# A change to a kernel

A Trainium2 kernel in raw Bass. Each change is traced through the code before it is run; then its result is given, and at the end why.

## The inputs

From the reference program:

~~~python
kernel_name = 'mk_conv_seq_d4_conv_nhwc768_r2_ee526c'
~~~

The reference program's inputs, by name, type and shape:

~~~text
x: float32 [2, 64, 64, 384]
L0_conv_w1: float32 [2, 8, 48, 48]
L0_conv_b1: float32 [2, 8, 48]
L0_conv_w2: float32 [2, 8, 48, 48]
L0_conv_b2: float32 [2, 8, 48]
L1_conv_ln1_g: float32 [384]
L1_conv_ln1_b: float32 [384]
L1_conv_ln2_g: float32 [384]
L1_conv_ln2_b: float32 [384]
L1_conv_w1: float32 [2, 8, 48, 48]
L1_conv_b1: float32 [2, 8, 48]
L1_conv_w2: float32 [2, 8, 48, 48]
L1_conv_b2: float32 [2, 8, 48]
L1_conv_mlp_w1: float32 [384, 1536]
L1_conv_mlp_b1: float32 [1536]
L1_conv_mlp_w2: float32 [1536, 384]
L1_conv_mlp_b2: float32 [384]
L2_conv_w1r: float32 [48, 48]
L2_conv_w1i: float32 [48, 48]
L2_conv_b1: float32 [48, 2]
L2_conv_w2r: float32 [48, 48]
L2_conv_w2i: float32 [48, 48]
L2_conv_b2: float32 [48, 2]
L3_conv_w1: float32 [8, 48, 48, 2]
L3_conv_b1: float32 [8, 48, 2]
L3_conv_w2: float32 [8, 48, 48, 2]
L3_conv_b2: float32 [8, 48, 2]
~~~

## The kernel

This version passes the check below. Parts that the changes do not touch are left out, as marked.

~~~python
from contextlib import ExitStack
import concourse.bass as bass
from concourse import mybir
ALU = mybir.AluOpType
ACT = mybir.ActivationFunctionType
F32 = mybir.dt.float32
F32R = mybir.dt.float32r
P = 128
BATCH, SIDE, CHANNELS = 2, 64, 384
BLOCKS, BLOCK = 8, 48
PAIR = 2 * BLOCK
PAIRS = CHANNELS // PAIR
HALF = SIDE // 2
HIDDEN = 4 * CHANNELS
KC, HC = CHANNELS // P, HIDDEN // P
# ... lines 16 to 18 left out
WPART = 2 * CHANNELS
WPARTS = KC * HIDDEN // WPART
# ... lines 21 to 24 left out
LAYERS = 4
SPAN = BATCH * HALF
CHAN = 8
# ... lines 28 to 45 stand in the diff
W_COLS = BIAS + 1
MINUS = ROWS
READY_SECOND = MINUS + BLOCK
READY_BIAS = READY_SECOND + PAIR
W_ALL = READY_BIAS + 1
W_STEPS = 6
class Layer:
    def __init__(self, index, kh, forward, inverse, act, shrink, norm):
        self.index, self.kh, self.forward, self.inverse = index, kh, forward, inverse
# ... lines 55 to 68 stand in the diff
        return slot, C_D2A if slot < BATCH else C_D2
LAYER = [Layer(0, SIDE, 1.0, 1.0 / SIDE, ACT.Relu, True, False),
         Layer(1, HALF, 1.0 / SIDE, 1.0, ACT.Gelu, False, True),
         Layer(2, SIDE, 1.0 / SIDE, 1.0, ACT.Relu, True, False),
         Layer(3, SIDE, 1.0 / SIDE, 1.0, ACT.Relu, True, False)]
SEGMENTS = [(0, BLOCKS), (BLOCKS, 2 * BLOCKS), (2 * BLOCKS, 4 * BLOCKS)]
UNITS = LAYERS * PAIRS
def layer_of(g):
    return LAYER[g // BLOCKS]
def groups_before(g):
    return sum(LAYER[n // BLOCKS].n for n in range(g))
GROUPS = [(g, t) for g in range(LAYERS * BLOCKS) for t in range(LAYER[g // BLOCKS].n)]
def spread_of(count):
# ... lines 82 to 109 stand in the diff
    return sum(TWINS * (2 if leads(n) else 4) for n in range(g)) + k * (2 if leads(g) else 4)
def z_shared_before(g, k=0):
    return sum(2 * TWINS for n in range(g) if leads(n)) + (2 * k if leads(g) else 0)
# ... lines 113 to 124 left out
def build(nc, x, consts, spectral, lncols, ln1, cols, w1, w2, b2, out):
    with ExitStack() as ctx:
        def sb(name, shape):
            return ctx.enter_context(nc.sbuf_tensor(name, shape, F32))
        def sbr(name, shape):
            return ctx.enter_context(nc.sbuf_tensor(name, shape, F32R))
        def sem(name):
            return ctx.enter_context(nc.semaphore(name))
        after = [nc.dram_tensor(f"after_{n}", (BATCH, SIDE * SIDE, CHANNELS), F32).ap() for n in range(4)]
        layer_in = [x, after[0], after[2], after[3]]
        layer_out = [after[0], after[1], after[3], out]
        const = sb("const", [P, C_COLS])
        lnrow = sb("lnrow", [P, 2, CHANNELS])
        colp = sb("colp", [P, HC + 2 * KC])
        stat = sb("stat", [P, 4, 6])
        mv = sb("mv", [P, SIDE, 2])
        rstd = sb("rstd", [P, SIDE])
        shift = sb("shift", [P, SIDE])
        lncol = sb("lncol", [P, 2, BLOCKS])
# ... lines 144 to 149 stand in the diff
        xs = [sb("xs0", [P, SIDE, PAIR])]
        with ExitStack() as scope:
            def sb(name, shape, dtype=F32):
                return scope.enter_context(nc.sbuf_tensor(name, shape, dtype))
            xs.extend([sb("xs1", [P, SIDE, PAIR]), sb("xs2", [P, SIDE, PAIR])])
            with nc.sbuf_tensor("wraw", [P, WPART], F32) as wraw:
                pass
# ... lines 157 to 167 stand in the diff
            def sb(name, shape, dtype=F32):
                return scope.enter_context(nc.sbuf_tensor(name, shape, dtype))
            om = sb("om", [P, 2, 4, CHANNELS])
# ... lines 171 to 185 left out
            gl = sb("gl", [P, 4, TOKENS], F32R)
            xh = sb("xh", [P, 2, 4, CHANNELS])
            mth[0] = sb("mth0", [P, KC, TOKENS], F32R)
# ... lines 189 to 197 stand in the diff
        x_loaded = [sem(f"x_loaded{n}") for n in range(3)]
        stored = [sem(f"stored{n}") for n in range(3)]
        x_first = sem("x_first")
        w_loaded, w_ready = [sem("w_loaded0"), sem("w_loaded1")], sem("w_ready")
        f1_done, f2_done, m1_done, m2_done = sem("f1_done"), sem("f2_done"), sem("m1_done"), sem("m2_done")
# ... lines 203 to 209 stand in the diff
        xt_ready = sem("xt_ready")
        st_done, mv_ready, rs_step, rstd_ready = sem("st_done"), sem("mv_ready"), sem("rs_step"), sem("rstd_ready")
        wpart_loaded, wpart_high = sem("wpart_loaded"), sem("wpart_high")
        w1_loaded, w1_low = sem("w1_loaded"), sem("w1_low")
        w2_loaded, w2_high, w2_low = sem("w2_loaded"), sem("w2_high"), sem("w2_low")
        m_loaded = [sem("m_loaded0"), sem("m_loaded1")]
        m_stored = [sem("m_stored0"), sem("m_stored1")]
        st2_done, mv2_ready, rs2_step, rstd2_ready = sem("st2_done"), sem("mv2_ready"), sem("rs2_step"), sem("rstd2_ready")
        xh_ready, skip_ready = sem("xh_ready"), sem("skip_ready")
        head_copied, tail_copied = sem("head_copied"), sem("tail_copied")
        turned, mt_ready, mt_high, mt_low = sem("turned"), sem("mt_ready"), sem("mt_high"), sem("mt_low")
        mm1_done, g_ready, g_high, g_low = sem("mm1_done"), sem("g_ready"), sem("g_high"), sem("g_low")
        mm2_done, om_ready = sem("mm2_done"), sem("om_ready")
        def basis(col, width=P):
            return const[:, col:col + width]
# ... lines 225 to 236 stand in the diff
            data = ps[j * SIDE:(j + 1) * SIDE, banks[0]:banks[1] + 1, :]
            return (to.rearrange("p (k b) c -> p k b c", b=BATCH),
                    data.rearrange("p b (c a k) -> p a k b c", a=2, k=HALF)[:, a])
# ... lines 240 to 244 left out
        block = ctx.enter_context(nc.Block())
        @block.sync
        def _(sp):
# ... lines 248 to 355 left out
        def _(pe):
            def f1(g, k):
                L = layer_of(g)
                chunk = CHUNKS * g + 2 * k + 1
                if L.norm and g == BLOCKS:
                    pe.wait_ge(rows_ready, SIDE)
                elif L.norm:
                    pe.wait_ge(xn_ready, chunk - CHUNKS * (BLOCKS + 1) + 1)
                else:
                    pe.wait_ge(xt_ready, chunk + 1 - (CHUNKS * BLOCKS if L.index > 1 else 0))
                free = z_before(g, k - 1 if leads(g) and k == TWINS - 1 else k)
                shared = z_shared_before(g, k - 1 if k == TWINS - 1 else 0)
                if free:
                    pe.wait_ge(z_ready, free)
                if shared:
                    pe.wait_ge(z_shared, shared)
# ... lines 372 to 377 stand in the diff
                        rows = slice(b * SIDE, (b + 1) * SIDE)
                        for j in range(2):
                            mm = pe.matmul(ps[j * SIDE:(j + 1) * SIDE, banks[b], c * SPAN:(c + 1) * SPAN],
                                           xn[rows, slot, first + j, :], const[rows, C_D1:C_D1 + SPAN],
                                           start=True, stop=True)
                mm.then_inc(f1_done, 1)
            def f2(g, t):
                L = layer_of(g)
                if t == 0:
                    pe.wait_ge(z_ready, z_before(g + 1))
                    if leads(g):
                        pe.wait_ge(z_shared, z_shared_before(g + 1))
                    if g == 0:
                        pe.wait_ge(s_second, 16)
                        pe.wait_ge(gap_clear, 1)
                start, size = L.groups[t]
                for n in range(size):
                    slot, col = L.column(start + n)
                    for a in range(2):
                        mm = pe.matmul(ps[a * SIDE:a * SIDE + BLOCK, F2_BANK, n * L.kh:(n + 1) * L.kh],
                                       z[:, g % 2, slot, :], basis(col + a * SIDE, L.kh), start=True, stop=True)
                mm.then_inc(f2_done, 1)
            def m1(g, t):
                L = layer_of(g)
# ... lines 402 to 407 left out
                for rows in (slice(0, SIDE), slice(SIDE, ROWS)):
                    mm = pe.matmul(ps[rows, M1_BANK, 0:width], w[unit % 2][0:MIX, g % 2, rows],
                                   zf[0:MIX, n % 2, 0:width], start=True, stop=True)
                mm.then_inc(m1_done, 1)
            def m2(g, t):
                L = layer_of(g)
                n = groups_before(g) + t
                pe.wait_ge(h_ready, n + 1)
                if n >= 2:
                    pe.wait_ge(u_ready, spread_of(n - 1))
                bank = M2_BANKS[n % 2]
# ... lines 419 to 424 stand in the diff
                        mm = pe.matmul(ps[b * SIDE:(b + 1) * SIDE, bank, p * PAIR:(p + 1) * PAIR],
                                       h[0:ROWS, n % 2, c * SIDE:(c + 1) * SIDE],
                                       mix[0:ROWS, g % 2, col:col + PAIR], start=True, stop=True)
                    mm.then_inc(m2_done, 1)
# ... lines 429 to 431 left out
                for q in range(size // BATCH):
                    for a in range(2):
                        col = READY_SECOND + a * BLOCK
                        mm = pe.matmul(ps[a * SIDE:(a + 1) * SIDE, bank, q * BLOCK:(q + 1) * BLOCK],
# ... lines 436 to 442 stand in the diff
                    if g == 0:
                        pe.wait_ge(s_const, 16)
# ... lines 445 to 473 stand in the diff
                    f1(first, k)
                for g in range(first, last):
                    L = layer_of(g)
                    for t in range(L.n):
                        if t:
# ... lines 479 to 521 stand in the diff
                if k >= 2:
                    pe.wait_ge(mt_ready, KC * r + k - 1 + i * (2 * KC))
                for j in range(4):
                    mm = pe.transpose(ps[:, TURN_BANKS[k % 2], j * P:(j + 1) * P],
                                      xh[:, r, j, k * P:(k + 1) * P], ident)
                mm.then_inc(turned, 1)
            def token_mlp():
                def first(r, i, n):
# ... lines 530 to 535 left out
                    for k in range(KC):
                        at = slice(k * HIDDEN + n * P, k * HIDDEN + (n + 1) * P)
                        for m, (a, b) in enumerate([(w1h, mth), (w1h, mtl), (w1l, mth)]):
                            mm = pe.matmul(ps[:, MM1_BANKS[n % 2], :], a[:, at], b[r][:, k, :],
                                           start=k == 0 and m == 0, stop=k == KC - 1 and m == 2)
                    mm.then_inc(mm1_done, 1)
                def second(r, i, n):
# ... lines 543 to 548 left out
                    for j in range(4):
                        part = slice(j * P, (j + 1) * P)
# ... lines 551 to 576 left out
        def _(act):
            def f1(g, k, pieces):
                act.wait_ge(f1_done, TWINS * g + k + 1)
                banks = LEAD_BANKS[k] if leads(g) else F1_BANKS
                for j, a in pieces:
                    to, data = spectrum_piece(g, k, j, a, banks)
                    act.activation(to, data, ACT.Copy, scale=layer_of(g).forward).then_inc(z_ready, 1)
# ... lines 584 to 591 left out
            def f2(g, t):
                L = layer_of(g)
                n = groups_before(g) + t
                act.wait_ge(f2_done, n + 1)
                width = L.groups[t][1] * L.kh
                to, data = zf[0:MIX, n % 2, 0:width], ps[0:MIX, F2_BANK, 0:width]
                if not L.norm:
                    act.activation(to, data, ACT.Copy).then_inc(zf_ready, 1)
                    return
                block = g - BLOCKS
                if g == BLOCKS and t == 0:
                    act.wait_ge(s_wts, 48)
                    act.wait_ge(col_ready, 1)
                done = act.activation(to, data, ACT.Identity, scale=lncol[0:MIX, 0, block:block + 1])
                if t:
                    done.then_inc(zf_ready, 1)
                else:
                    done.then_inc(zf_part, 1)
                    act.wait_ge(zf_part, block + 1)
                    step = slice(0, BATCH * L.kh, L.kh)
                    act.activation(zf[0:BLOCK, n % 2, step], ps[0:BLOCK, F2_BANK, step], ACT.Identity,
                                   scale=lncol[0:BLOCK, 0, block:block + 1],
                                   bias=lncol[0:BLOCK, 1, block:block + 1]).then_inc(zf_ready, 1)
            def m1(g, t):
                L = layer_of(g)
# ... lines 617 to 621 left out
            def m2(g, t):
                L = layer_of(g)
                act.wait_ge(m2_done, groups_before(g) + t + 1)
                bank = M2_BANKS[(groups_before(g) + t) % 2]
# ... lines 626 to 641 stand in the diff
            def spectral(first, last):
                if LAYER[first // BLOCKS].norm:
                    for r in range(SIDE):
# ... lines 645 to 647 left out
                for g in range(first, last):
                    L = layer_of(g)
                    for t in range(L.n):
                        late = at_slot(L.f1_at, t - 1) if g + 1 < last else []
# ... lines 652 to 657 stand in the diff
                            m1(g, t - 1)
# ... lines 659 to 682 stand in the diff
                            m2(g - 1, L.n - 1)
                        if g == 1 and 1 <= t <= WPARTS:
                            split(t - 1)
                g = last - 1
                m1(g, layer_of(g).n - 1)
# ... lines 688 to 694 stand in the diff
                act.wait_ge(turned, KC * r + k + 1 + i * (2 * KC))
                act.activation(mt[:, k, :], ps[:, TURN_BANKS[k % 2], :], ACT.Identity,
                               scale=colp[:, HC + k:HC + k + 1],
                               bias=colp[:, HC + KC + k:HC + KC + k + 1]).then_inc(mt_ready, 1)
            def token_mlp():
                def first(r, i, n):
# ... lines 701 to 705 left out
                    act.activation(gh[:, n % 4, :], g[:, n % 2, :], ACT.Copy).then_inc(g_high, 1)
# ... lines 707 to 711 left out
                def body(i, last):
                    tile(0, i, (1, i))
                    tile(1, i, None if last else (0, i + 1))
# ... lines 715 to 721 stand in the diff
                for n in range(HC // 2):
                    split_second(n)
# ... lines 724 to 736 left out
        def _(dve):
            def f1(g, k):
                dve.wait_ge(f1_done, TWINS * g + k + 1)
                for j, a in PIECES[2:4]:
                    to, data = spectrum_piece(g, k, j, a, LEAD_BANKS[k])
                    dve.tensor_scalar(to, data, layer_of(g).forward, None, ALU.mult).then_inc(z_shared, 1)
            def m2(g, t):
                L = layer_of(g)
                dve.wait_ge(m2_done, groups_before(g) + t + 1)
# ... lines 746 to 751 stand in the diff
                        dve.wait_ge(u_ready, spread_of(groups_before(g) + t))
                    dve.tensor_scalar(part, data, LAMBDA, -LAMBDA, ALU.min, ALU.max).then_inc(clamped, 1)
# ... lines 754 to 799 stand in the diff
                if n == CHUNKS:
                    dve.wait_ge(mv_ready, SIDE)
                    dve.wait_ge(rstd_ready, ROWCHUNKS)
                    dve.wait_ge(x_loaded[buffer_of(unit)], LOADS * (uses_before(unit) + 1))
                if k == 0 and g % 2 == 0:
                    dve.wait_ge(x_loaded[buffer_of(unit)], LOADS * (uses_before(unit) + 1))
                dve.wait_ge(sum_ready, n - RING + 1)
                to = xn[:, n % RING]
                mean = mv[:, :, 0].unsqueeze(1).to_broadcast([P, CHAN, SIDE])
                dve.tensor_tensor(to, channels(g, k), mean, ALU.subtract).then_inc(centred, 1)
                dve.wait_ge(centred, n - CHUNKS + 1)
                dve.tensor_tensor(to, to, rstd[:, :].unsqueeze(1).to_broadcast([P, CHAN, SIDE]),
                                  ALU.mult).then_inc(xn_ready, 1)
            def split_first(n):
# ... lines 814 to 818 left out
                dve.tensor_tensor(low, raw, high, ALU.subtract).then_inc(w1_low, 1)
            def spectral(first, last):
                norm = LAYER[first // BLOCKS].norm
                for k in range(TWINS):
                    f1(first, k)
                if norm:
                    for n in range(CHUNKS, CHUNKS + AHEAD):
                        centre(n)
# ... lines 827 to 861 stand in the diff
                    normalise(0, 0)
            def statistics(r, i):
                dve.wait_ge(m_loaded[r], 16 * BATCH + i * (16 * BATCH))
                for j in range(4):
                    dve.bn_stats(stat[:, j, :], xm[:, r, j, :]).then_inc(st2_done, 1)
                dve.wait_ge(st2_done, 4 * (r + 1) + i * 8)
                dve.tensor_copy(counts[:, :], stat[:, :, 0])
                for j in range(4):
                    dve.bn_aggr(mv2[:, r, j, :], stat[:, j, :]).then_inc(mv2_ready, 1)
# ... lines 871 to 927 left out
        def _(pool):
# ... lines 929 to 1009 left out
                    if g == 1:
                        weights(1)
# ... lines 1012 to 1020 stand in the diff
            spectral(*SEGMENTS[1])
            weights(2 * PAIRS + 1)
# ... lines 1023 to 1025 left out
def host_constants():
    import numpy as np
    n, f = np.arange(SIDE), 2 * np.pi / SIDE
    half = np.arange(HALF)
    col = np.stack([np.cos(f * np.outer(n, half)), -np.sin(f * np.outer(n, half))], 1)
    col[:, 1, 0] = (-1.0) ** n
# ... lines 1032 to 1039 stand in the diff
    d2a, d2b = np.block([[c, -s], [o, o]]), np.block([[o, o], [c, -s]])
    d5 = np.block([[c, s], [-s, c]])
    d5h = np.concatenate([d5[0:HALF], d5[SIDE:SIDE + HALF], np.zeros((SIDE, P))], 0)
# ... lines 1043 to 1049 left out
def pack_spectral(w1, b1, w2, b2, one):
    import numpy as np
    t = np.zeros((BLOCKS, P, W_COLS), np.float32)
    for row in range(2):
        rows = slice(row * SIDE, row * SIDE + BLOCK)
        for to in range(2):
# ... lines 1056 to 1064 left out
    for row in range(2):
# ... lines 1066 to 1103 left out
~~~

## The check

Each version is built for the chip and then run in the instruction-level simulator with its race detector on. The run must end, and the outputs must be finite and agree with the reference within bounds. A version can fail by a data race, a semaphore race, a deadlock, NaN or inf, wrong values, a read of memory that it has not written, or a refusal by the build. The simulator fills memory that was never written with NaN and refuses most reads of bytes that still belong to an earlier tile.

## Change 1, to the kernel above

~~~diff
--- before.py
+++ after.py
@@ -28,18 +28,22 @@
 CHUNKS = BLOCK // CHAN
 TWINS = CHUNKS // 2
 PIECES = ((0, 0), (0, 1), (1, 1), (1, 0))
+BURST_ROWS, BURST_PART = 32, 16
+BURSTS = SIDE // BURST_ROWS
 ROWCHUNK = 8
 ROWCHUNKS = SIDE // ROWCHUNK
 PARTS = 4
 PART_ROWS = SIDE // PARTS
 COLS = 8
 RING = CHUNKS
-AHEAD = 3
+AHEAD = 2
 STATS = PAIRS + 1
 SIGNS = 5
 C_D1 = 0
 C_D2, C_D2A, C_D2B, C_SIGN = [SPAN + P * n for n in range(4)]
-C_ID, C_D5, C_D5H, C_D6, C_COLS = [C_SIGN + SIGNS + P * n for n in range(5)]
+C_ID, C_D5, C_D5H, C_D6 = [C_SIGN + SIGNS + P * n for n in range(4)]
+C_COLS = C_D6 + 2 * SIDE
+TWO = BLOCK // 2
 ROWS = ONE_ROW + 1
 MIX = SIDE + BLOCK
 SECOND, BIAS = ROWS, ROWS + PAIR
@@ -55,14 +59,14 @@
         self.act, self.shrink, self.norm = act, shrink, norm
         self.full = kh == SIDE
         self.spread = 2 * BATCH if self.full else BATCH
-        self.first_rows = 1 if self.full else 0
+        self.first_burst = 1 if self.full else 0
         sizes = [6, 8, 8, 8, 8, 8, 8, 6, 6] if self.full else [16] * 4
         starts = [sum(sizes[:n]) for n in range(len(sizes))]
         self.groups = list(zip(starts, sizes))
         self.n = len(sizes)
-        self.f1_at = [0, 3, 6] if self.full else [0, 1, 2]
-        self.centre_at = [0, 0, 1, 2, 2, 3]
-        self.f5_at = [2, 3, 4, 5, 6, 7] if self.full else [1, 1, 2, 2, 3, 3]
+        self.f1_at = [2, 4, 6] if self.full else [1, 2, 3]
+        self.centre_at = [0, 1, 1, 2, 3, 3]
+        self.f5_at = [2, 3, 4, 5, 6, 6] if self.full else [1, 1, 2, 2, 3, 3]
     def column(self, slot):
         if slot >= SPAN:
             return slot - SPAN, C_D2B
@@ -82,28 +86,21 @@
     return sum(layer_of(g).spread for g, _ in GROUPS[:count])
 def imag_of(count):
     return sum(BATCH for g, _ in GROUPS[:count] if layer_of(g).norm)
-def drains(g, k):
-    last = [b for _, b in SEGMENTS if g < b][0]
-    return g == last - 1 or g == last - 2 and k >= layer_of(g).first_rows
-ROW_CHUNKS = [(g, k) for g in range(LAYERS * BLOCKS) for k in range(ROWCHUNKS)]
-def row_bank(g, k):
-    return 1 if drains(g, k) and k % 2 else 0
-def rows_to_clear(g, k):
-    n = ROWCHUNKS * g + k
-    earlier = [m for m in range(n) if row_bank(*ROW_CHUNKS[m]) == row_bank(g, k)]
-    return earlier[-1] + 1 if earlier else 0
+def segment_of(g):
+    return [segment for segment in SEGMENTS if segment[0] <= g][-1]
+def full_before(g):
+    return sum(layer_of(n).full for n in range(g))
 def shrunk_before(g):
     return sum(LAYER[n // BLOCKS].n for n in range(g) if LAYER[n // BLOCKS].shrink)
 def buffer_of(unit):
     return unit % 3 if unit < 2 * PAIRS else (unit - 2 * PAIRS) % 3
 def uses_before(unit):
     return sum(buffer_of(n) == buffer_of(unit) for n in range(unit))
-def rows_at(g, t):
+def bursts_at(g, t):
     if not layer_of(g).full:
-        return [(g - 2, 2 * t), (g - 2, 2 * t + 1)]
-    if t == layer_of(g).n - 1:
-        return [(g - 1, 0)]
-    return [(g - 2, t + 1)] if t < ROWCHUNKS - 1 else []
+        return [(g - 2, r) for r in range(BURSTS)] if t == 0 else []
+    return {1: [(g - 2, 1)], layer_of(g).n - 1: [(g - 1, 0)]}.get(t, [])
+STATS_AT = {0: (0, 1), 2: (2,), 3: (3,), 4: (4,), 5: (5,), 6: (6,), 7: (7,)}
 def leads(g):
     return any(g == first for first, _ in SEGMENTS)
 def z_before(g, k=0):
@@ -144,6 +141,7 @@
         mv2 = sb("mv2", [P, 2, 4, 2])
         rstd2 = sb("rstd2", [P, 2, 4])
         power = sb("power", [P, 1])
+        turned_last = sb("turned_last", [P, 2, BLOCK])
         eps = sb("eps", [P, 1])
         counts = sb("counts", [P, 4])
         w1h = sbr("w1h", [P, KC * HIDDEN])
@@ -157,11 +155,12 @@
             st = sb("st", [P, SIDE, STATS, 6])
             xn = sb("xn", [P, RING, CHAN, SIDE])
             z = sb("z", [P, 2, SPAN, BLOCK])
-            u = sb("u", [P, 2, BLOCK, SPAN + BATCH])
+            u = sb("u", [P, 2, BATCH, TWO, 2, HALF])
+            last = sb("last", [P, 2, BATCH, BLOCK])
             zf = sb("zf", [P, 2, COLS * SIDE])
             h = sb("h", [P, 2, COLS * SIDE])
             clamp = sb("clamp", [P, COLS * BLOCK])
-            v = sb("v", [P, 2, SIDE, BLOCK])
+            v = sb("v", [P, 2, BATCH, SIDE, TWO])
             wstage = sb("wstage", [P, 2, 2, W_COLS])
             w = [sb(f"w{n}", [P, 2, W_ALL]) for n in range(2)]
         with ExitStack() as scope:
@@ -189,9 +188,9 @@
             mtl[0] = sb("mtl0", [P, KC, TOKENS], F32R)
             gh = sb("gh", [P, 4, TOKENS], F32R)
         ps = ctx.enter_context(nc.psum_tensor("ps", [P, 8, 512], F32))
-        F1_BANKS, M2_BANKS, F6_BANKS = (0, 1), (4, 7), (6, 0)
-        F2_BANK, M1_BANK, F5_BANK = 2, 3, 5
-        LAST_BANKS = (F5_BANK, M1_BANK)
+        F1_BANKS, M2_BANKS, F5_BANKS = (0, 1), (4, 7), (5, 6)
+        F2_BANK, M1_BANK = 2, 3
+        BURST_BANKS, LAST_BURST_BANKS = (*F1_BANKS, *F5_BANKS), (M1_BANK, *M2_BANKS, F1_BANKS[0])
         LEAD_BANKS = (F1_BANKS, (6, 7), F1_BANKS)
         TURN_BANKS, MM1_BANKS, MM2_BANKS = (6, 7), (4, 5), (0, 1, 2, 3)
         s_first, s_second, s_const, s_wts = sem("s_first"), sem("s_second"), sem("s_const"), sem("s_wts")
@@ -203,7 +202,8 @@
         f5_done, f6_done = sem("f5_done"), sem("f6_done")
         z_ready, zf_ready, h_ready = sem("z_ready"), sem("zf_ready"), sem("h_ready")
         clamped, u_ready, v_ready = sem("clamped"), sem("u_ready"), sem("v_ready")
-        res_ready, gap_clear, u_clear = sem("res_ready"), sem("gap_clear"), sem("u_clear")
+        res_ready, gap_clear = sem("res_ready"), sem("gap_clear")
+        last_ready, last_done, last_kept, v_whole = sem("last_ready"), sem("last_done"), sem("last_kept"), sem("v_whole")
         u_imag, z_shared = sem("u_imag"), sem("z_shared")
         centred, xn_ready, rows_ready, sum_ready = sem("centred"), sem("xn_ready"), sem("rows_ready"), sem("sum_ready")
         gained, zf_part, u_part, col_ready = sem("gained"), sem("zf_part"), sem("u_part"), sem("col_ready")
@@ -225,12 +225,25 @@
         ident = basis(C_ID)
         LOADS = 16 * BATCH * PARTS
         TURN_AT = 8
+        LAST_AT, LAST_SLOT, LAST_MOVES = COLS * BLOCK, 2, 16 * 2 * BATCH
         def image(a, b, first, rows, unit):
             i = unit % PAIRS
             return a[b].rearrange("(h w) c -> w h c", w=SIDE)[:, first:first + rows, i * PAIR:(i + 1) * PAIR]
-        def residual(g, first, rows):
-            n = g % 2
-            return xs[buffer_of(g // 2)][:, first:first + rows, n * BLOCK:(n + 1) * BLOCK]
+        def residual(g, first, half):
+            channel = g % 2 * BLOCK + half * TWO
+            return xs[buffer_of(g // 2)][:, first:first + BURST_PART, channel:channel + TWO]
+        def modes(g, rows, b, start, size):
+            return u[rows, g % 2, b].rearrange("p t j k -> p j t k")[:, :, :, start // BATCH:min(start + size, SPAN) // BATCH]
+        def inverse_bank(g, k):
+            if g + 1 < segment_of(g)[1]:
+                return F5_BANKS[k % 2]
+            return (M1_BANK, M2_BANKS[groups_before(g + 1) % 2])[k % 2]
+        def last_bank(g):
+            if g + 1 < segment_of(g)[1]:
+                return M2_BANKS[(groups_before(g + 1) + LAST_SLOT) % 2]
+            return M2_BANKS[(groups_before(g + 1) - 1) % 2]
+        def burst_banks(g, r):
+            return LAST_BURST_BANKS if r and g + 1 == segment_of(g)[1] else BURST_BANKS
         def spectrum_piece(g, k, j, a, banks):
             first = 2 * k * CHAN + j
             to = z[a * SIDE:(a + 1) * SIDE, g % 2, :, first:first + 2 * CHAN - 1:2]
@@ -372,6 +385,8 @@
                 banks = LEAD_BANKS[k] if leads(g) else F1_BANKS
                 if leads(g) and g and k == 1:
                     pe.wait_ge(res_ready, ROWCHUNKS * g)
+                if k == 0 and g - 3 >= segment_of(g)[0]:
+                    pe.wait_ge(res_ready, ROWCHUNKS * (g - 3) + 6)
                 for c in range(CHAN):
                     slot, first = (chunk - 1 + c // (CHAN // 2)) % RING, c % (CHAN // 2) * 2
                     for b in range(BATCH):
@@ -419,6 +434,8 @@
                 mix = w[g // 2 % 2]
                 start, size = L.groups[t]
                 if L.full:
+                    if t == LAST_SLOT and g > segment_of(g)[0]:
+                        f5_last(g - 1)
                     for c in range(size):
                         p, b = c // BATCH, c % BATCH
                         col = READY_SECOND if start + c < SPAN else MINUS
@@ -436,7 +453,16 @@
                                        h[0:ROWS, n % 2, q * SIDE:(q + 1) * SIDE],
                                        mix[0:ROWS, g % 2, col:col + BLOCK], start=True, stop=True)
                 mm.then_inc(m2_done, 1)
-            def f5(g, k, bank=F5_BANK, reuse=1):
+            def f5_last(g):
+                pe.wait_ge(last_ready, 2 * BATCH * full_before(g + 1))
+                bank = last_bank(g)
+                if g + 1 == segment_of(g)[1]:
+                    pe.wait_ge(u_ready, spread_of(groups_before(g + 1)))
+                for b in range(BATCH):
+                    mm = pe.matmul(ps[b * SIDE:(b + 1) * SIDE, bank, LAST_AT:LAST_AT + BLOCK],
+                                   basis(C_D5 + SIDE, SIDE), last[:, g % 2, b, :], start=True, stop=True)
+                mm.then_inc(last_done, 1)
+            def f5(g, k):
                 L = layer_of(g)
                 n = CHUNKS * g + k
                 if k == 0:
@@ -445,29 +471,45 @@
                     pe.wait_ge(u_ready, spread_of(groups_before(g + 1)))
                     if L.norm:
                         pe.wait_ge(u_imag, imag_of(groups_before(g + 1)))
-                    if L.norm and g % BLOCKS < 2:
-                        pe.wait_ge(u_clear, 2)
-                if n >= reuse:
-                    pe.wait_ge(v_ready, n + 1 - reuse)
+                if k < 2 and g - 1 >= segment_of(g)[0] and g + 1 < segment_of(g)[1]:
+                    pe.wait_ge(res_ready, ROWCHUNKS * (g - 1) + 7 + k)
+                if n >= 2:
+                    pe.wait_ge(v_ready, n - 1)
+                b, bank = k // TWINS, inverse_bank(g, k)
                 for c in range(CHAN):
+                    first = k % TWINS * CHAN + c
                     for a in range(2):
                         mm = pe.matmul(ps[a * SIDE:(a + 1) * SIDE, bank, c * SIDE:(c + 1) * SIDE],
-                                       u[:, g % 2, k * CHAN + c, BATCH * a:BATCH * a + SPAN],
+                                       u[:, g % 2, b, first].rearrange("p j k -> p (j k)"),
                                        basis((C_D5 if L.full else C_D5H) + a * SIDE, SIDE),
                                        start=True, stop=True)
                 mm.then_inc(f5_done, 1)
-            def f6(g, k):
-                n = ROWCHUNKS * g + k
-                if k == 0:
+            def f6(g, r):
+                first, last = segment_of(g)
+                column = C_D6 if layer_of(g).full else C_D6 + SIDE
+                if r == 0:
                     pe.wait_ge(v_ready, CHUNKS * (g + 1))
-                clear = rows_to_clear(g, k)
-                if clear:
-                    pe.wait_ge(res_ready, clear)
-                rows = slice(k * ROWCHUNK, (k + 1) * ROWCHUNK)
-                for a in range(2):
-                    mm = pe.matmul(ps[a * SIDE:(a + 1) * SIDE, F6_BANKS[row_bank(g, k)], 0:ROWCHUNK * BLOCK],
-                                   basis(C_D6 + a * SIDE, SIDE), v[:, g % 2, rows, :].rearrange("p h c -> p (h c)"),
-                                   start=True, stop=True)
+                    if layer_of(g).full:
+                        pe.wait_ge(v_whole, LAST_MOVES * full_before(g + 1))
+                    if g + 1 == last:
+                        pe.wait_ge(res_ready, ROWCHUNKS * g)
+                    elif layer_of(g).full:
+                        pe.wait_ge(z_ready, z_before(min(g + 3, last)))
+                elif g + 1 == last:
+                    pe.wait_ge(res_ready, ROWCHUNKS * g + 1)
+                else:
+                    pe.wait_ge(res_ready, ROWCHUNKS * g + 4)
+                for step in range(2):
+                    for n, bank in enumerate(burst_banks(g, r)):
+                        part, half = n // 2, n % 2
+                        a = part ^ step
+                        quadrant = slice((2 * a + half) * HALF, (2 * a + half + 1) * HALF)
+                        rows = slice(r * BURST_ROWS + part * BURST_PART, r * BURST_ROWS + (part + 1) * BURST_PART)
+                        for b in range(BATCH):
+                            mm = pe.matmul(ps[b * SIDE:(b + 1) * SIDE, bank, 0:BURST_PART * TWO],
+                                           const[quadrant, column:column + SIDE],
+                                           v[quadrant, g % 2, b, rows, :].rearrange("p h c -> p (h c)"),
+                                           start=step == 0, stop=step == 1)
                 mm.then_inc(f6_done, 1)
             def spectral(first, last):
                 for k in range(TWINS):
@@ -479,43 +521,37 @@
                             m1(g, t - 1)
                         elif g > first:
                             m1(g - 1, layer_of(g - 1).n - 1)
-                        rows = [r for r in rows_at(g, t) if r[0] >= first]
+                        bursts = [r for r in bursts_at(g, t) if r[0] >= first]
                         ahead = at_slot(L.f1_at, t) if g + 1 < last else []
                         behind = at_slot(L.f5_at, t) if g > first else []
                         if not L.full:
-                            for r in rows[0:1]:
-                                f6(*r)
-                        f2(g, t)
-                        if L.full:
-                            for r in rows:
-                                f6(*r)
                             for k in ahead:
                                 f1(g + 1, k)
-                        for k in behind[0:1]:
-                            f5(g - 1, k)
-                        if not L.full:
-                            for r in rows[1:]:
-                                f6(*r)
+                        f2(g, t)
+                        for r in bursts[0:1]:
+                            f6(*r)
+                        if L.full:
                             for k in ahead:
                                 f1(g + 1, k)
-                        for k in behind[1:]:
+                        for k in behind:
                             f5(g - 1, k)
                         if t:
                             m2(g, t - 1)
                         elif g > first:
                             m2(g - 1, layer_of(g - 1).n - 1)
+                        for r in bursts[1:]:
+                            f6(*r)
                 g = last - 1
                 m1(g, layer_of(g).n - 1)
-                for k in range(L.first_rows, 4):
-                    f6(g - 1, k)
+                for r in range(L.first_burst, BURSTS):
+                    f6(g - 1, r)
                 m2(g, layer_of(g).n - 1)
-                f6(g - 1, 4)
                 for k in range(CHUNKS):
-                    if k < 3:
-                        f6(g - 1, 5 + k)
-                    f5(g, k, LAST_BANKS[k % 2], 2)
-                for k in range(ROWCHUNKS):
-                    f6(g, k)
+                    f5(g, k)
+                    if k == 1 and L.full:
+                        f5_last(g)
+                for r in range(BURSTS):
+                    f6(g, r)
             def turn(r, i, k):
                 if k == 0:
                     pe.wait_ge(xh_ready, 4 * (r + 1) + i * 8)
@@ -626,16 +662,25 @@
                 start, size = L.groups[t]
                 for b in range(BATCH):
                     part = slice(SIDE + b * HALF, SIDE + (b + 1) * HALF)
-                    act.activation(u[HALF:SIDE, g % 2, :, start + b:start + size:BATCH],
-                                   ps[part, bank, 0:size // BATCH * BLOCK].rearrange("p (s c) -> p c s", c=BLOCK),
+                    act.activation(modes(g, slice(HALF, SIDE), b, start, size),
+                                   ps[part, bank, 0:size // BATCH * BLOCK].rearrange("p (s j t) -> p j t s", j=2, t=TWO),
                                    ACT.Copy).then_inc(u_imag, 1)
-            def f5(g, k, bank=F5_BANK):
+            def f5(g, k):
                 act.wait_ge(f5_done, CHUNKS * g + k + 1)
                 if k == 0 and g >= 2:
-                    act.wait_ge(f6_done, ROWCHUNKS * (g - 1))
-                act.activation(v[:, g % 2, :, k * CHAN:(k + 1) * CHAN],
-                               ps[:, bank, :].rearrange("p (c h) -> p h c", h=SIDE), ACT.Copy,
+                    act.wait_ge(f6_done, BURSTS * (g - 1))
+                first = k % TWINS * CHAN
+                act.activation(v[:, g % 2, k // TWINS, :, first:first + CHAN],
+                               ps[:, inverse_bank(g, k), :].rearrange("p (c h) -> p h c", h=SIDE), ACT.Copy,
                                scale=layer_of(g).inverse).then_inc(v_ready, 1)
+            def place_last(g):
+                act.wait_ge(v_ready, CHUNKS * (g + 1))
+                act.wait_ge(last_kept, full_before(g + 1))
+                for b in range(BATCH):
+                    for j in range(2):
+                        row = SIDE + j * HALF
+                        act.dma_start(v[row:row + 1, g % 2, b], turned_last[b * SIDE:(b + 1) * SIDE, g % 2, j * TWO:(j + 1) * TWO]
+                                      ).then_inc(v_whole, 16)
             def split(m):
                 act.wait_ge(wpart_loaded, 16 * (m + 1))
                 act.activation(w1h[:, m * WPART:(m + 1) * WPART], wraw[:, :], ACT.Copy).then_inc(wpart_high, 1)
@@ -652,6 +697,8 @@
                         ahead = at_slot(L.f1_at, t) if g + 1 < last else []
                         behind = at_slot(L.f5_at, t) if g > first else []
                         if L.full:
+                            if t == L.f5_at[-1] + 1 and g > first:
+                                place_last(g - 1)
                             for k in late:
                                 f1(g + 1, k, PIECES[2:3])
                         if t:
@@ -659,24 +706,19 @@
                         elif g > first:
                             m1(g - 1, layer_of(g - 1).n - 1)
                         if not L.full:
-                            for k in late:
-                                f1(g + 1, k, PIECES[2:4])
+                            for k in ahead:
+                                f1(g + 1, k, PIECES[0:2])
                         f2(g, t)
                         if L.full:
                             for k in late:
                                 f1(g + 1, k, PIECES[3:4])
                             for k in ahead:
                                 f1(g + 1, k, PIECES[0:2])
-                        for k in behind[0:1]:
+                        else:
+                            for k in ahead:
+                                f1(g + 1, k, PIECES[2:4])
+                        for k in behind:
                             f5(g - 1, k)
-                        if not L.full:
-                            for k in ahead:
-                                f1(g + 1, k, PIECES[0:1])
-                        for k in behind[1:]:
-                            f5(g - 1, k)
-                        if not L.full:
-                            for k in ahead:
-                                f1(g + 1, k, PIECES[1:2])
                         if L.norm and t:
                             m2(g, t - 1)
                         elif L.norm and g > first:
@@ -688,7 +730,9 @@
                 if layer_of(g).norm:
                     m2(g, layer_of(g).n - 1)
                 for k in range(CHUNKS):
-                    f5(g, k, LAST_BANKS[k % 2])
+                    f5(g, k)
+                if layer_of(g).full:
+                    place_last(g)
             def turn(r, i, k):
                 if r == 0 and k == 0 and first_of(i):
                     act.wait_ge(s_wts, 48)
@@ -715,7 +759,7 @@
                 def split_second(n):
                     at = slice(n * CHANNELS, (n + 1) * CHANNELS)
                     act.activation(w2h[:, at], w2raw[:, at], ACT.Copy).then_inc(w2_high, 1)
-                act.wait_ge(res_ready, ROWCHUNKS * (2 * BLOCKS - 1) + 1)
+                act.wait_ge(res_ready, ROWCHUNKS * (2 * BLOCKS - 1) + 2)
                 act.activation(xm[:, 0, :, CHANNELS - PAIR:], xs[buffer_of(2 * PAIRS - 1)][:, 0:4, :],
                                ACT.Copy).then_inc(head_copied, 1)
                 act.wait_ge(w2_loaded, 16)
@@ -746,6 +790,8 @@
                 bank = M2_BANKS[(groups_before(g) + t) % 2]
                 start, size = L.groups[t]
                 if L.full:
+                    if t == LAST_SLOT and g > segment_of(g)[0]:
+                        f5_last(g - 1)
                     pairs = size // BATCH
                     part, data = clamp[:, 0:pairs * PAIR], ps[:, bank, 0:pairs * PAIR]
                     if groups_before(g) + t:
@@ -754,46 +800,57 @@
                     dve.wait_ge(clamped, shrunk_before(g) + t + 1)
                     for b, a in ((0, 0), (0, 1), (1, 1), (1, 0)):
                         mine, to = slice(b * SIDE, (b + 1) * SIDE), slice(a * SIDE, (a + 1) * SIDE)
-                        whole, limited = (d[mine].rearrange("p (s a c) -> p a c s", a=2, c=BLOCK)[:, a]
+                        if start + size > SPAN:
+                            whole, limited = (d[mine, (pairs - 1) * PAIR + a * BLOCK:][:, 0:BLOCK] for d in (ps[:, bank, 0:pairs * PAIR], clamp[:, 0:pairs * PAIR]))
+                            dve.tensor_tensor(last[to, g % 2, b, :], whole, limited, ALU.subtract).then_inc(last_ready, 1)
+                        kept = (min(start + size, SPAN) - start) // BATCH
+                        whole, limited = (d[mine].rearrange("p (s a j t) -> p a j t s", a=2, j=2, t=TWO)[:, a, :, :, 0:kept]
                                           for d in (data, part))
-                        dve.tensor_tensor(u[to, g % 2, :, start + b:start + size:BATCH], whole, limited,
-                                          ALU.subtract).then_inc(u_ready, 1)
+                        dve.tensor_tensor(modes(g, to, b, start, size), whole, limited, ALU.subtract).then_inc(u_ready, 1)
                     return
                 for b in range(BATCH):
                     data = ps[b * HALF:(b + 1) * HALF, bank, 0:size // BATCH * BLOCK]
-                    dve.tensor_copy(u[0:HALF, g % 2, :, start + b:start + size:BATCH],
-                                    data.rearrange("p (s c) -> p c s", c=BLOCK)).then_inc(u_ready if t else u_part, 1)
+                    dve.tensor_copy(modes(g, slice(0, HALF), b, start, size),
+                                    data.rearrange("p (s j t) -> p j t s", j=2, t=TWO)).then_inc(u_ready if t else u_part, 1)
                 if t == 0:
                     block = g - BLOCKS
                     if block == 0:
                         dve.wait_ge(s_wts, 48)
                     dve.wait_ge(u_part, BATCH * (block + 1))
-                    mean = u[0:1, g % 2, :, 0:BATCH]
-                    offset = lnrow[0:1, 1, block * BLOCK:(block + 1) * BLOCK].unsqueeze(2).to_broadcast([1, BLOCK, BATCH])
-                    dve.scalar_tensor_tensor(mean, offset, float(SIDE), mean, ALU.mult, ALU.add).then_inc(u_ready, BATCH)
-            def f6(g, k):
-                n = ROWCHUNKS * g + k
-                L = layer_of(g)
-                if L.norm and k == 0:
+                    offset = lnrow[0:1, 1, block * BLOCK:(block + 1) * BLOCK].rearrange("p (j t) -> p j t", j=2)
+                    for b in range(BATCH):
+                        mean = u[0:1, g % 2, b, :, :, 0].rearrange("p t j -> p j t")
+                        dve.scalar_tensor_tensor(mean, offset, float(SIDE), mean, ALU.mult, ALU.add).then_inc(u_ready, 1)
+            def f5_last(g):
+                dve.wait_ge(last_done, full_before(g + 1))
+                if full_before(g) >= 2:
+                    dve.wait_ge(v_whole, LAST_MOVES * (full_before(g) - 1))
+                dve.tensor_scalar(turned_last[:, g % 2, :], ps[:, last_bank(g), LAST_AT:LAST_AT + BLOCK], layer_of(g).inverse, None,
+                                  ALU.mult).then_inc(last_kept, 1)
+            def f6(g, r):
+                if layer_of(g).norm and r == 0:
                     dve.wait_ge(sum_ready, CHUNKS * (g - BLOCKS + 1))
-                dve.wait_ge(f6_done, n + 1)
-                to = residual(g, k * ROWCHUNK, ROWCHUNK)
-                dve.tensor_tensor(to, ps[:, F6_BANKS[row_bank(g, k)], 0:ROWCHUNK * BLOCK].rearrange("p (h c) -> p h c", c=BLOCK),
-                                  to, ALU.add).then_inc(res_ready, 1)
+                dve.wait_ge(f6_done, BURSTS * g + r + 1)
+                for n, bank in enumerate(burst_banks(g, r)):
+                    to = residual(g, r * BURST_ROWS + n // 2 * BURST_PART, n % 2)
+                    dve.tensor_tensor(to, ps[:, bank, 0:BURST_PART * TWO].rearrange("p (h c) -> p h c", c=TWO),
+                                      to, ALU.add).then_inc(res_ready, 1)
+            def row_statistics(g, k):
                 last = g >= BLOCKS - 2
-                if L.index == 0 and (g % 2 or last):
-                    dve.wait_ge(res_ready, n + 1)
-                    if g == 1 and k == 0:
-                        dve.wait_ge(wpart_high, WPARTS)
+                if g % 2 == 0 and not last:
+                    return
+                dve.wait_ge(res_ready, ROWCHUNKS * g + 2 * (k // 2 + 1))
+                if g == 1 and k == 0:
+                    dve.wait_ge(wpart_high, WPARTS)
+                for r in range(k * ROWCHUNK, (k + 1) * ROWCHUNK):
+                    data = xs[buffer_of(g // 2)][:, r, :]
+                    if last:
+                        data = data[:, g % 2 * BLOCK:(g % 2 + 1) * BLOCK]
+                    dve.bn_stats(st[:, r, g - PAIRS + 1 if last else g // 2, :], data).then_inc(st_done, 1)
+                if g == BLOCKS - 1:
+                    dve.wait_ge(st_done, (STATS - 1) * SIDE + (k + 1) * ROWCHUNK)
                     for r in range(k * ROWCHUNK, (k + 1) * ROWCHUNK):
-                        data = xs[buffer_of(g // 2)][:, r, :]
-                        if last:
-                            data = data[:, g % 2 * BLOCK:(g % 2 + 1) * BLOCK]
-                        dve.bn_stats(st[:, r, g - PAIRS + 1 if last else g // 2, :], data).then_inc(st_done, 1)
-                    if g == BLOCKS - 1:
-                        dve.wait_ge(st_done, (STATS - 1) * SIDE + (k + 1) * ROWCHUNK)
-                        for r in range(k * ROWCHUNK, (k + 1) * ROWCHUNK):
-                            dve.bn_aggr(mv[:, r, :], st[:, r].rearrange("p a b -> p (a b)")).then_inc(mv_ready, 1)
+                        dve.bn_aggr(mv[:, r, :], st[:, r].rearrange("p a b -> p (a b)")).then_inc(mv_ready, 1)
             def centre(n):
                 g, k = BLOCKS + n // CHUNKS, n % CHUNKS
                 unit = g // 2
@@ -827,35 +884,42 @@
                 for g in range(first, last):
                     L = layer_of(g)
                     for t in range(L.n):
-                        rows = [r for r in rows_at(g, t) if r[0] >= first]
+                        bursts = [r for r in bursts_at(g, t) if r[0] >= first]
                         ahead = [CHUNKS * (g + 1 - first) + k + AHEAD for k in at_slot(L.centre_at, t)] if norm else []
                         ahead = [n for n in ahead if n < CHUNKS * (last - first)]
-                        for r in rows[0:1]:
+                        for n in ahead:
+                            centre(n)
+                        for r in bursts[0:1]:
                             f6(*r)
-                        for n in ahead[0:1]:
-                            centre(n)
-                        for r in rows[1:]:
-                            f6(*r)
-                        for n in ahead[1:]:
-                            centre(n)
+                        if L.index == 0 and g - 2 >= first:
+                            for k in STATS_AT.get(t, ()):
+                                row_statistics(g - 2, k)
                         if t:
                             m2(g, t - 1)
                         elif g > first:
                             m2(g - 1, layer_of(g - 1).n - 1)
+                        for r in bursts[1:]:
+                            f6(*r)
                         if norm:
                             n = 2 * (L.n * (g - last + 2) + t) - L.n
                             if 0 <= n < HC:
                                 split_first(n)
                                 split_first(n + 1)
                 g = last - 1
-                for k in range(L.first_rows, 4):
-                    f6(g - 1, k)
                 m2(g, layer_of(g).n - 1)
-                for k in range(4, ROWCHUNKS):
-                    f6(g - 1, k)
-                for k in range(ROWCHUNKS):
-                    f6(g, k)
-                    if norm and k == 2:
+                for r in range(L.first_burst, BURSTS):
+                    f6(g - 1, r)
+                if L.full:
+                    f5_last(g)
+                if L.index == 0:
+                    for k in range(ROWCHUNKS):
+                        row_statistics(g - 1, k)
+                for r in range(BURSTS):
+                    f6(g, r)
+                    if L.index == 0:
+                        for k in range(r * ROWCHUNKS // BURSTS, (r + 1) * ROWCHUNKS // BURSTS):
+                            row_statistics(g, k)
+                    if norm and r == 0:
                         dve.wait_ge(head_copied, 1)
                         statistics(0, 0)
                 if norm:
@@ -1012,9 +1076,6 @@
             spectral(*SEGMENTS[0])
             pool.wait_ge(s_wts, 48)
             pool.tensor_scalar(lncol[:, 1, :], lncol[:, 1, :], float(SIDE), None, ALU.mult).then_inc(col_ready, 1)
-            pool.wait_ge(f5_done, CHUNKS * BLOCKS)
-            for n in range(2):
-                pool.memset(u[0:SIDE, n, :, SPAN:], 0.0).then_inc(u_clear, 1)
             for k in range(ROWCHUNKS):
                 root(k)
             weights(PAIRS + 1)
@@ -1032,8 +1093,9 @@
     d1 = np.tile(col.reshape(SIDE, SPAN), (BATCH, 1))
     inv = 2 * col.transpose(1, 2, 0)
     inv[:, 0] /= 2
-    inv[1] = np.roll(inv[1], -1, 0)
-    d6 = np.einsum("akw,bd->akbdw", inv, np.eye(BATCH)).reshape(P, P)
+    cut = inv.copy()
+    cut[1, 0] = 0
+    d6 = np.concatenate([np.repeat(t[:, None], 2, 1).reshape(P, SIDE) for t in (inv, cut)], 1)
     c, s = np.cos(f * np.outer(n, n)), np.sin(f * np.outer(n, n))
     o = np.zeros((SIDE, SIDE))
     d2 = np.block([[c, -s], [s, c]])
~~~

### Trace

1. The hunks, in the diff's order.
   - Constants: BURST_ROWS 32, BURST_PART 16, BURSTS 2; AHEAD 3 to 2; C_COLS rewritten; TWO 24.
   - `Layer`: `first_burst` (1 if full, else 0); new `f1_at`, `centre_at`, `f5_at`.
   - Helpers: `segment_of`, `full_before`, `bursts_at`, `STATS_AT`.
   - Buffers: `turned_last`, `last`; `u` and `v` reshaped.
   - Banks: F5 (5,6), bursts (0,1,5,6), last bursts (3,4,7,0).
   - Semaphores: `last_ready`, `last_done`, `last_kept`, `v_whole` added; `u_clear` removed.
   - PE: f1 wait, `f5_last`, f5, f6, loop and tail order.
   - ACT: imaginary copy, f5, `place_last`, loop order, head copy threshold.
   - DVE: m2 layout, `f5_last`, f6 by burst, `row_statistics`, loop and tail order.
   - Pool: memset of `u` removed. Host: `d6` becomes `inv` and `cut`.

2. Constants. Four blocks from C_ID put C_D6 at the old place, and `C_D6 + 2 * SIDE` equals the old C_COLS. `d6` concatenates two [128, 64] tables, so the width agrees.

3. Layout of `u` and the Nyquist term. For full layers the last group has start 60 and size 6. Hence `kept` = (64-60)//2 = 2 and `modes` covers columns 30:32, shape [64, 2, 24, 2], as does the sliced operand. The third pair goes to `last`, four increments of `last_ready` per group, matching `2 * BATCH * full_before(g + 1)`. The MINUS mix columns and the imaginary half of C_D5 are kept, as in the shifted window that was removed. The Nyquist result lands on rows 64 and 96 of `v`, index 0 of each half, where un-rolled `inv[1, 0]` is (-1)^n. For the norm layer `cut` zeroes that row. The removed memset covered columns 64 and 65 of the old `u`, which no longer exist.

4. Can `f5_last` collide in PSUM? For g inside a segment it writes columns 384:432 of the bank that `m2(g + 1, 2)` uses, whose width is 4*96 = 384. PE has waited `u_ready` for that bank. DVE calls `f5_last` only after `dve.wait_ge(m2_done, groups_before(g) + t + 1)`, so it reads after PE has finished that bank. Closed.

5. Can `v_whole` be met by the wrong DMA? One group adds 4*16 = 64 = LAST_MOVES. `place_last(g+1)` waits `v_ready` of `f5(g+1)`, which PE issues after `f6(g, 0)`, whose wait needs all 64 of group g. Two sets never overlap in a way that satisfies the wait early. The Trainium skill says a DMA's data has landed only at the full count, which this wait takes. The source [64, 24] and target [1, 64, 24] hold 1536 elements each; whether the builder accepts the differing ranks is not shown.

6. Burst banks, full layers, a middle group. `f6(g-2, 0)` runs at t=8 of iteration g-1. Banks 0 and 1 are guarded by `z_before(g+1)`, banks 5 and 6 by `v_ready`. `f6(g-2, 1)` at t=1 waits res_ready 8(g-2)+4. `f1(g+1, 0)` at t=2 waits 8(g-2)+6, which means banks 0 and 1 are read; f5 at k=0,1 waits +7 and +8 for banks 5 and 6. These close. DVE issues `f6(g-1, 0)` at t=8 too, so in a full segment's tail the wait 8(g-1)+4 for burst 1 is met by work DVE has already queued.

7. Result counts. A burst adds four to `res_ready`, in order rows 0-15 (two halves), then rows 16-31. That is two per 16 rows, as with 8-row chunks. The ACT head copy waits 8*15+2, both halves of rows 0-15 of g=15, and reads rows 0:4. Consistent.

8. Norm segment, ring. `centre` at t=3 takes n=12,13 for the first group and reuses slots of n=6,7, which `f1(g+1, 0)` reads at t=1. DVE has by then passed `m2(g, 1)`, queued on PE after that f1. Closed.

9. Norm segment, inside the loop. `bursts_at` gives both bursts of g-2 at t=0. PE order is f2, `f6(g-2, 0)`, `m2(g-1, 3)`, `f6(g-2, 1)`. DVE order is `f6(g-2, 0)`, `m2(g-1, 3)`, `f6(g-2, 1)`. The same order on both engines, so burst 1's wait for 8(g-2)+4 is met.

10. Norm segment, tail, g = 15, L non-full, `first_burst` = 0. Iteration 15 has done bursts of g=13 only, so both bursts of g=14 are left. PE runs:
   `m1(g, layer_of(g).n - 1)`, then `for r in range(L.first_burst, BURSTS): f6(g - 1, r)`, then `m2(g, layer_of(g).n - 1)`.
   DVE runs:
   `m2(g, layer_of(g).n - 1)`, then `for r in range(L.first_burst, BURSTS): f6(g - 1, r)`.
   Do the two orders agree? PE issues `f6(14, 0)`. For `f6(14, 1)`, g+1 = 15 is not the end 16, so the last branch applies: `pe.wait_ge(res_ready, ROWCHUNKS * g + 4)`, which is 8*14+4 = 116.

11. Who raises `res_ready` from 112 to 116? Of the printed lines only DVE's `f6` increments it, and `f6(14, 0)` stands behind DVE's `m2(15, 3)`. That begins with `dve.wait_ge(m2_done, groups_before(g) + t + 1)`, i.e. groups_before(15)+4. PE has issued m2(15, 0..2), giving groups_before(15)+3. The fourth increment comes from `m2(15, 3)`, behind PE's blocked `f6(14, 1)`. PE waits for DVE and DVE for PE. The removed DVE loop, `for k in range(L.first_rows, 4): f6(g - 1, k)` ahead of m2, was what used to serve PE's tail bursts.

12. Does another path release it? ACT's `m2` of g=15 also waits `m2_done`, and raises only `u_imag`. No instruction between them is skipped, so the cycle holds on every schedule. The full segments escape since their first burst is issued at t=8.

13. Weighing. Layout, banks and new semaphores close; the DMA's ranks leave a small build doubt. The first segment should complete, then the norm segment is expected to stop at its tail, with PE at res_ready 116 and DVE at `m2_done`. A hang is forecast.

Verdict before the run: it deadlocks (chance of passing: 4 in 100).

### Result

The version failed with a data race.

~~~text
PsumBankConflict: PSUM bank conflict (core 0): PE WRITE(ps) and the earlier PE WRITE(ps) both use PSUM bank 0, partitions 0-31, and nothing orders them: the earlier instruction is PE instruction #805 and engine PE is only synchronized with PE instructions through #782. PSUM collision: two Tensor Engine matmuls from different row tiles (stationary operands at SBUF partitions 0 and 64, tiling mode 32x64) write the same PSUM bank quadrant (partitions 0-63 and 0-63) without ordering. The PE array runs different row tiles of one tiling mode concurrently; on trn2 this is NRT error 1004 (PSUM_COLLISION) at 4 or more fp32 columns per matmul and silently wrong sums at 1-2 columns.
Prior Instruction I-1423 :  PE Matmult wait:S[z_ready]>=30 out=[dt.float32@ps_set:[[4096, 64], [1, 384]]] in=[dt.float32@v_set:[[6144, 32], [1, 384]], dt.float32@const_set+837:[[965, 32], [1, 64]]] start_tensor_calc=True stop_tensor_calc=False tile_size=(32, 64) tile_position=(0, 0) 
Current Instruction I-1431 :  PE Matmult out=[dt.float32@ps_set:[[4096, 64], [1, 384]]] in=[dt.float32@v_set+393216:[[6144, 32], [1, 384]], dt.float32@const_set+62597:[[965, 32], [1, 64]]] start_tensor_calc=False stop_tensor_calc=True tile_size=(32, 64) tile_position=(64, 0) 
~~~

## Trying a fix

The message names two PE matmuls writing bank 0, partitions 0-31: I-1423, stationary at partition 0, and I-1431, at partition 64. In `f6`, bank n takes quadrant n at step 0 and, through `a = part ^ step`, quadrant n ^ 2 at step 1. These row tiles can run together, and nothing between the steps waits. The rewritten `f6` set this off. Each sum needs both quadrants, so step 1 must wait for step 0's completion; one wait inside `f6` serves every burst. Later bursts already wait through `res_ready`, directly or through an intervening `f1` or `f5`. Steps 10 and 11 separately hold: in the norm tail PE wants `res_ready` 116 while DVE awaits `m2(15, 3)`. DVE must take the remaining bursts before that `m2`, as PE does.

~~~diff
--- before.py
+++ after.py
@@ -200,5 +200,5 @@
         w_loaded, w_ready = [sem("w_loaded0"), sem("w_loaded1")], sem("w_ready")
         f1_done, f2_done, m1_done, m2_done = sem("f1_done"), sem("f2_done"), sem("m1_done"), sem("m2_done")
-        f5_done, f6_done = sem("f5_done"), sem("f6_done")
+        f5_done, f6_done, f6_half = sem("f5_done"), sem("f6_done"), sem("f6_half")
         z_ready, zf_ready, h_ready = sem("z_ready"), sem("zf_ready"), sem("h_ready")
         clamped, u_ready, v_ready = sem("clamped"), sem("u_ready"), sem("v_ready")
@@ -501,4 +501,7 @@
                     pe.wait_ge(res_ready, ROWCHUNKS * g + 4)
                 for step in range(2):
+                    if step:
+                        mm.then_inc(f6_half, 1)
+                        pe.wait_ge(f6_half, BURSTS * g + r + 1)
                     for n, bank in enumerate(burst_banks(g, r)):
                         part, half = n // 2, n % 2
@@ -907,7 +910,7 @@
                                 split_first(n + 1)
                 g = last - 1
-                m2(g, layer_of(g).n - 1)
                 for r in range(L.first_burst, BURSTS):
                     f6(g - 1, r)
+                m2(g, layer_of(g).n - 1)
                 if L.full:
                     f5_last(g)
~~~

The last step 0 matmul raises `f6_half`; matmuls complete in order, so the wait covers all eight. Bursts run once each in rising order, so the count is `BURSTS * g + r + 1`. On DVE, `f6(14, 0)` now raises `res_ready` to 116 before `m2(15, 3)`, and the full tails match PE's order too. The risk is a later fault that the early stop hid, in the left-out lines or the new `v_whole` transfers. A pass is more likely than not. Chance of passing: 72 in 100.

The patched version passed the check.

The pass confirms that step 0 is now ordered before step 1; it was not run on a chip. The patch cures the race and gives up the overlap of a burst's two steps. The DVE hunk was not tested alone. "DVE must take the remaining bursts before that `m2`" is too strong: PE's wait for 116 needs `f6(14, 0)` alone, and `f6(14, 1)` could follow DVE's `m2(15, 3)`. The printed code shows no further place to mend.

## Why change 1 failed

The deciding rule stands in the message and in the Trainium skill's PSUM page: different row tiles may not write one PSUM bank at once, and software must order them. `start` and `stop` govern accumulation, not timing. The removed `f6` used all 128 rows in each matmul, hence no second row tile.

A run on a chip could fail as well: for such writes at the same time the PSUM page measured error 1004 at four or more fp32 columns, and each matmul here writes 384.

The trace in hindsight. Step 6 is where it was missed. It checked the burst banks only against earlier readers and other stages, and never ran `for step in range(2):` against itself. Writing out `quadrant` for bank 0 gives rows 0 and then 64, which the row-tile rule then decides.

Step 13's "Layout, banks and new semaphores close" repeats the miss of step 6 as to the banks, and its "The first segment should complete" is false: the run stopped at `f6(0, 0)`, in the first segment.

The deadlock of steps 10 to 12 agrees with the printed code, but it lies later, and no run reached it with the unpatched tail. The patched version does not have it: DVE now serves `f6(14, 0)` before its own `m2(15, 3)`, so PE's wait before `f6(14, 1)` can be met.

To carry over. When matmuls that take different row slices write one PSUM bank, whether or not they accumulate, work out each slice's start partition. Between matmuls of different row tiles of one tiling mode that write the same bank and partitions, look for a wait on the earlier one's completion, direct or through another engine, or an explicit drain.
